# A change to a kernel

A Trainium2 kernel in raw Bass. Each change is traced through the code before it is run; then its result is given, and at the end why.

## The kernel

This version passes the check below. Parts that the changes do not touch are left out, as marked.

~~~python
from contextlib import ExitStack, contextmanager
import itertools
import numpy as np
import concourse.bass as bass
from concourse import mybir
def build_program(nc, t, out):
    f32, i32 = mybir.dt.float32, mybir.dt.int32
    ALU, ACT, AX = mybir.AluOpType, mybir.ActivationFunctionType, mybir.AxisListType
    ds = bass.ds
    P = 128
    N, D = t["x"].shape
    E, ED = t["edge_attr_16"].shape
    LAYERS = t["L1_gnn_W1"].shape[0]
    HEADS, DK = t["L0_gnn_rel_att"].shape[:2]
    J = 4
    CHUNK = J * P
    CHUNKS = -(-E // CHUNK)
    EP = CHUNKS * CHUNK
    WINDOWS = -(-N // P)
    NP = WINDOWS * P
    PAD_DST = NP - 1
    assert PAD_DST >= N
    STEPS = CHUNKS + WINDOWS - 1
    LAST = STEPS
    assert STEPS % 2 == 0 and CHUNKS % 4 == 0 and WINDOWS % 2 == 1
    RING = 7
    GROUP = 7
    assert CHUNKS % RING == 0 and WINDOWS % GROUP == 0
    FLAT = EP // P
    FH = J * HEADS
    AGGW = D + HEADS + 1
    COLS = D + HEADS + 1
# ... lines 33 to 44 left out
    N_STEP = LAST + 1
    N_AGG = LAST + 1
    ctx = ExitStack()
    with ctx:
        def sb(name, shape, dt=f32):
            return ctx.enter_context(nc.sbuf_tensor(name, shape, dt))
        def pb(name, shape, dt=f32):
            return ctx.enter_context(nc.psum_tensor(name, shape, dt))
        def sem(name):
# ... lines 54 to 60 stand in the diff
        kv_d = dram("kv_rows", (NP, 2 * D))
        tab_d = dram("node_rows", (2, NP, D))
        v_d = dram("value_rows_by_edge", (CHUNKS, P, J * D))
        score_d = dram("scores_by_edge", (EP * HEADS,))
        weight_d = dram("weights_by_edge", (EP * HEADS,))
        attr_sorted_d = dram("edge_attr_sorted", (EP, ED))
        gate_d = dram("gates_by_edge", (CHUNKS, P, J * D))
        words_d = dram("step_words_by_field", (5, 2 * P), i32)
        away_d = dram("distances_by_step", (2 * P, CHUNK))
# ... lines 70 to 77 left out
        scan_a = q_res[:, :, :].rearrange("p w d -> p (w d)")[:, 0:FLAT * HEADS]
        scan_b = sums[:, 0:FLAT * HEADS]
        rows = sb("rows", [P, RING * J * COLS])
# ... lines 81 to 83 left out
        ring = slots_of(rows[:, :])
        dst_rows = rows[:, 0:RING * CHUNK].rearrange("p (s e) -> p s e", s=RING)
        vals = rows[:, :].rearrange("p (s j k) -> p s j k", s=RING, j=J)
# ... lines 87 to 94 left out
        sum_words = early[0:1, 0:TURNS_ * SUM_WORDS].bitcast(i32).rearrange("a (i n) -> a i n", n=SUM_WORDS)
        row_words = early[0:1, TURNS_ * SUM_WORDS:TURNS_ * (SUM_WORDS + ROW_WORDS)].bitcast(i32)\
# ... lines 97 to 115 left out
        dst_flat = nodes[:, 2 * GROUP_WORDS:2 * GROUP_WORDS + FLAT]
# ... lines 117 to 119 left out
        part = sb("part", [P, 2, FH])
        group_nmr = sb("group_nmr", [P, GROUP])
# ... lines 122 to 131 stand in the diff
        same_next = dst_words[:, FLAT:2 * FLAT]
        from_left = dst_words[:, 2 * FLAT:3 * FLAT]
        from_right = dst_words[:, 3 * FLAT:4 * FLAT]
        sort_mine = rows[:, 0:FLAT]
# ... lines 136 to 142 stand in the diff
        edge_nb = sb("edge_nb", [P, 2])
        iota_f = sb("iota_f", [P, P])
# ... lines 145 to 148 left out
        last_i = early[0:1, 2 * CHUNKS:3 * CHUNKS].bitcast(i32)
        last_step = early[0:1, 3 * CHUNKS:4 * CHUNKS]
        free_at = sb("free_at", [1, CHUNKS], i32)
# ... lines 152 to 157 left out
        div_i = sb("div_i", [P, WINDOWS], i32)
        table_f = sb("table_f", [P, 3, 2])
        pos_f = sb("pos_f", [P, 3, 2])
        tabi = sb("tabi", [P, 2], i32)
        word = sb("word", [P, 5, 2], i32)
        chunk_of = sb("chunk_of", [P, 2], i32)
# ... lines 164 to 170 stand in the diff
        dinv = sb("dinv", [P, WINDOWS])
        group_stats = sb("group_stats", [P, GROUP, 6])
# ... lines 173 to 195 left out
        zeros = sb("zeros", [P, (EP - E) * ED // P])
# ... lines 197 to 209 left out
        consts_made = sem("consts_made")
        padded = sem("padded")
        padded_stored = sem("padded_stored")
# ... lines 213 to 257 left out
        sources_moved = sem("sources_moved")
        edges_moved = sem("edges_moved")
# ... lines 260 to 265 stand in the diff
        spilled = [sem(f"spilled{r}") for r in range(RING)]
        dst_row_landed = [sem(f"dst_row_landed{r}") for r in range(RING)]
# ... lines 268 to 277 left out
        segsum_ready = sem("segsum_ready")
# ... lines 279 to 284 left out
        gates_added = sem("gates_added")
# ... lines 286 to 313 left out
        L1_PASS = 2
        CONV_PASS = L1_PASS + LAYERS
        LIN_PASS = CONV_PASS + 2
        GATE_TURNS = CHUNKS // UNROLL
        assert CHUNKS % UNROLL == 0 and UNROLL % 2 == 0 and GATE_TURNS < LAST // UNROLL
        sum_no = lambda k: k - 1
        WORD_LOADS = 11
        N_ODD = LAST + 3
        onehot_no = lambda k, s: k * N_ONEHOT + s + (1 if isinstance(k, int) and k == 0 else N_ODD - N_ONEHOT + 1)\
            + (2 * (k - CONV_PASS) if isinstance(k, int) and k > CONV_PASS else 0)
        GROUPS = WINDOWS // GROUP
        def wait_alone(eng, name, semaphore, value):
            eng.wait_ge(semaphore, value).then_inc(waits_alone[name], 1)
        def one_before(value, count):
            return nc.s_assert_within(value - 1, 0, count - 2, skip_runtime_bounds_check_because="it is inside an If of value != 0")
        class Chain:
            def __init__(self, eng, semaphore, base=0):
                self.eng, self.sem, self.base, self.n = eng, semaphore, base, 0
            def __call__(self, ins, alone=False):
                ins.then_inc(self.sem, 1)
                self.n += 1
                if alone:
# ... lines 336 to 339 left out
        class StepRow:
            def __init__(self, rows, at):
                self.rows, self.at = rows, at
            def get(self, field, most, step=0):
                shift, mask = field
                value = (self.rows[self.at + step] >> shift) & mask
                return nc.s_assert_within(value, 0, most, skip_runtime_bounds_check_because="the table holds no more")
            def ends(self, step):
                return (self.rows[self.at + step] >> END_[0]) != 0
        def each_step(eng, name, body, after=None, buffers=2, behind=None, turns=(0, LAST // UNROLL)):
# ... lines 350 to 353 left out
            def make_turn(i):
                rows_, regs = load_rows(i * UNROLL)
                for n in range(UNROLL):
                    body(i * UNROLL + (n + 1), (n + 1) % buffers, i * (UNROLL // 2) + (n + 1) // 2, StepRow(rows_, n + 1 + BEFORE))
                    if behind is not None and n + 1 in behind:
                        turn_ = StepRow(rows_, UNROLL + BEFORE)
                        with eng.If(turn_.ends(-1 - UNROLL)):
                            behind[n + 1](turn_.get(GROUP_, GROUPS - 1, -1 - UNROLL))
                if after is not None:
                    after(i * UNROLL + UNROLL, StepRow(rows_, UNROLL + BEFORE))
                for r in regs:
                    eng.free_register(r)
# ... lines 366 to 371 left out
            if end - begin == 1:
                make_turn(begin)
            else:
                with engine_loop(eng, begin, end) as i:
                    make_turn(i)
        def engine_loop(eng, first, end):
            return eng.Fori(first, end)
        def each_turn(eng, name, table, columns, body, turns=(0, LAST // UNROLL)):
            def make_turn(i):
                regs = [eng.alloc_register(f"{name}_word{n}_{next(load_no)}") for n in range(columns.stop - columns.start)]
                eng.load(regs, table[0:1, ds(i, 1), columns].rearrange("a i n -> a (i n)"))
                body(i, [eng.snap(r, donate=True) for r in regs])
                for r in regs:
                    eng.free_register(r)
            begin, end = turns
            if end - begin == 1:
                make_turn(begin)
            else:
                with engine_loop(eng, begin, end) as i:
                    make_turn(i)
# ... lines 392 to 399 left out
        def up_to(value, most):
            return nc.s_assert_within(value, 0, most, skip_runtime_bounds_check_because="the table holds no more")
# ... lines 402 to 424 left out
        def is_first(s):
            return isinstance(s, int) and s == 0
        def if_unsorted(eng, name):
# ... lines 428 to 430 left out
            return eng.If(eng.snap(flag, min_val=0, max_val=EP) != 0)
        ATTR_SPLIT = next(q for q in range(128, 0, -1) if E % q == 0 and q % 16 == 0) if E % 16 == 0 else 1
        full = (E // FLAT)
        rest = E - full * FLAT
# ... lines 435 to 460 left out
        @block.sync
# ... lines 462 to 468 stand in the diff
                sp.dma_start(tile_[full:full + 1, 0:rest], t[name][full * FLAT:E].rearrange("(p i) -> p i", p=1))\
                    .then_inc(dst_loaded, 16)
            whole = (N // P) * P
            sp.dma_start(x_res[:, 0:N // P, :], t["x"][0:whole, :].rearrange("(w p) d -> p w d", p=P))\
# ... lines 473 to 480 stand in the diff
                sp.dma_start(dst, src).then_inc(params_loaded, 16)
            sp.wait_ge(padded_stored, 32)
            sp.wait_ge(consts_made, 3)
            flat_rows = dst_d.rearrange("(p i) -> p i", p=P)
            sp.dma_start(edge_nb[1:P, 0:1], flat_rows[0:P - 1, FLAT - 1:FLAT]).then_inc(nb_loaded, 16)
            sp.dma_start(edge_nb[0:P - 1, 1:2], flat_rows[1:P, 0:1]).then_inc(nb_loaded, 16)
            with if_unsorted(sp, "sp"):
                sp.wait_ge(attr_padded, 32)
                with sp.Fori(0, FLAT) as i:
                    wait_alone(sp, "sp", batches_moved, i + 1)
                    sp.dma_start(sort_attr, attr_d.rearrange("(p i) k -> p i k", p=P)[:, ds(i, 1), :]
# ... lines 492 to 498 stand in the diff
                sp.dma_start(edge_nb[1:P, 0:1], flat_rows[0:P - 1, FLAT - 1:FLAT]).then_inc(sort_reloaded, 16)
                sp.dma_start(edge_nb[0:P - 1, 1:2], flat_rows[1:P, 0:1]).then_inc(sort_reloaded, 16)
                sp.wait_ge(sort_reloaded, 64)
            sp.dma_start(last_f[0:1, :], dst_d.rearrange("(a c i) -> a c i", a=1, i=CHUNK)[:, :, CHUNK - 1])\
# ... lines 503 to 518 left out
            dst_by_chunk = dst_d.rearrange("(c a i) -> c a i", a=1, i=CHUNK)
# ... lines 520 to 522 left out
                sp.dma_start(by_chunk(score_d)[:, ds(turn * RING, RING), :], score[:, ds(turn * RING, RING), :])\
                    .then_inc(scores_stored, 16)
# ... lines 525 to 542 stand in the diff
                            .then_inc(dst_row_landed[r], 16)
                    if kind == "edges":
                        sp.dma_start(gates[:, r, :, :], gate_d[ds(c, 1)].rearrange("c p (j d) -> p (c j) d", d=D))\
                            .then_inc(gates_landed[r], 16)
                    if kind == "values":
# ... lines 548 to 552 left out
                def spill(c, r, turn):
                    wait_alone(sp, "sp", rows_landed[r], (turn + 1) * (16 * J))
                    sp.dma_start(v_d[ds(c, 1)].rearrange("c p (j d) -> p (c j) d", d=D),
                                 kv_rows[:, r, :, D:2 * D]).then_inc(spilled[r], 16)
                def follow(turn, r):
# ... lines 558 to 571 stand in the diff
                    fill(r, r)
                    if kind == "scores" and r >= 1:
                        tell_dst_row(r - 1, 0)
                    if kind == "scores" and r >= SPILL_LAG:
# ... lines 576 to 582 stand in the diff
                        if kind == "scores":
                            wait_alone(sp, "sp", read_sem, freed[early + r])
                            sp.wait_ge(spilled[r], turn * 16).then_inc(slot_free, 1)
                        elif gathers:
                            sp.wait_ge(read_sem, freed[early + r] + read_base).then_inc(slot_free, 1)
                        else:
                            wait_alone(sp, "sp", read_sem, freed[early + r] + read_base)
                        fill(turn * RING + r, r)
                        if kind == "values" and r == 0 and more:
                            load_weights(turn + 1, 1 - half)
                        if kind == "scores":
                            follow(turn, r)
                            if r == 1 and early:
# ... lines 596 to 610 stand in the diff
                        spill((TURNS - 1) * RING + r, r, TURNS - 1)
            def load_words():
# ... lines 613 to 630 left out
            chunk_pass(0, "scores", products_made, 0, also=load_words)
            for r in range(RING):
                sp.wait_ge(spilled[r], 16 * (CHUNKS // RING))
            sp.wait_ge(score_added, N_STEP)
            store_scores(TURNS - 2)
            store_scores(TURNS - 1)
# ... lines 637 to 647 left out
            def load_weights(turn, half):
                sp.dma_start(score[:, ds(turn * RING, RING), :], by_chunk(weight_d)[:, ds(turn * RING, RING), :])\
                    .then_inc(weights_loaded[half], 16)
            load_weights(0, 0)
            chunk_pass(1, "values", segsum_ready, 0, also=lambda: load_weights(1, 1))
            def layer_loads(l):
                one = lambda a: a[ds(l, 1)]
                sp.dma_start(w1[:, :], one(t["L1_gnn_W1"]).rearrange("l a b -> (l a) b")).then_inc(layer_weights, 16)
                sp.dma_start(w2[:, :], one(t["L1_gnn_W2"]).rearrange("l a b -> (l a) b")).then_inc(layer_weights, 16)
                sp.dma_start(b1_col[:, :], one(t["L1_gnn_b1"]).rearrange("l a -> a l")).then_inc(layer_weights, 16)
                for n, name in enumerate(("L1_gnn_b2", "L1_gnn_gamma", "L1_gnn_beta")):
# ... lines 659 to 675 stand in the diff
                           allow_small_or_imprecise_dtypes=True)
            nc.gpsimd.iota(node_id[:, :], [[P, WINDOWS + 1]], base=0, channel_multiplier=1,
# ... lines 678 to 689 left out
            nc.gpsimd.memset(ident[:, :], 0.0).then_inc(consts_made, 1)
            pool.wait_ge(consts_made, 2)
            nc.gpsimd.affine_select(out=ident[:, :], in_=ident[:, :], compare_op=ALU.not_equal, fill=1.0,
                                    base=0, pattern=[[-1, P]], channel_multiplier=1).then_inc(consts_made, 1)
            with if_unsorted(pool, "pool"):
                pool.sem_inc(batches_moved, 1)
# ... lines 696 to 712 stand in the diff
                pairs_before = 0 if first else (k - 1) * (CHUNKS // (2 * RING))
                gates_before = (k - L1_PASS) * (CHUNKS // RING)
                def tell_rows(r, turn):
                    if gated:
                        wait_alone(pool, "pool", gates_landed[r], (gates_before + turn + 1) * 16)
                    pool.wait_ge(rows_landed[r], (before + turn + 1) * (16 * J)).then_inc(rows_ready, 1)
                def body(c, n, pair):
                    half, r = divmod(n, RING)
                    turn = pair * 2 + half
                    if r == 0:
                        pool.wait_ge(idx_loaded[half], (pairs_before + pair + 1) * 16)
                    wait_alone(pool, "pool", slot_free, before * RING + c + 1)
# ... lines 725 to 731 stand in the diff
                        elif j == J - 2 and not is_first(c):
                            tell_rows((r - 1) % RING, turn if r >= 1 else turn - 1)
                each_chunk(pool, 2 * RING, body)
                for r in range(RING - 2 if first else RING - 1, RING):
                    tell_rows(r, CHUNKS // RING - 1)
# ... lines 737 to 740 left out
            gather_pass(0, kv_d)
# ... lines 742 to 744 left out
            for g in range(2):
                pool.indirect_dma_start(away_rows[:, g, :], None, dst_d.rearrange("(c e) -> c e", e=CHUNK),
                                        bass.IndirectOffsetOnAxis(ap=chunk_of[:, g:g + 1], axis=0)).then_inc(away_fetched, 16)
            wait_alone(pool, "pool", weights_loaded[0], 16)
            nc.gpsimd.memset(vals[:, :, :, D + HEADS:COLS], 1.0).then_inc(ones_set, 1)
            def weigh(c, n, pair):
                half, r = divmod(n, RING)
                if r == 0:
                    wait_alone(pool, "pool", weights_loaded[half], (pair + 1) * 16)
                wait_alone(pool, "pool", values_landed[r], (pair * 2 + half + 1) * 16)
# ... lines 755 to 760 left out
                        .to_broadcast([P, J, HEADS, DK]),
                    op=ALU.mult).then_inc(weighted, 1)
# ... lines 763 to 772 stand in the diff
            pe.wait_ge(consts_made, 3)
            pe.wait_ge(order_counted, 1)
            nc.tensor.matmul(ps_mm[1][:, 0:1], ones_row[:, :], sort_small[:, 0:1], start=True, stop=True)\
                .then_inc(order_summed, 1)
            with if_unsorted(pe, "pe"):
                pe.wait_ge(sort_tri_made, 1)
                with pe.Fori(0, NP) as i:
                    wait_alone(pe, "pe", sort_counted, i + 1)
                    nc.tensor.matmul(ps_mm[1][:, 0:1], sort_tri, sort_run[:, FLAT - 1:FLAT], start=True, stop=True)
                    nc.tensor.matmul(ps_mm[1][:, 1:2], ones_row[:, :], sort_run[:, FLAT - 1:FLAT], start=True, stop=True)\
# ... lines 783 to 795 left out
            def project(w, u):
                pe.wait_ge(h0t_ready, w + 1)
                if not (isinstance(w, int) and w < 2):
# ... lines 799 to 801 left out
            def turn_h0(w, u, turn):
                pe.wait_ge(h0_ready, w + 1)
                if not (isinstance(w, int) and w < 2):
# ... lines 805 to 822 left out
            def spread_with_gates(s, u, turn, row):
# ... lines 824 to 830 left out
                if isinstance(s, int) and s == CHUNKS:
# ... lines 832 to 873 left out
            def sum_weighted(slot, u, marked_by, marked):
                pe.wait_ge(marked_by, marked)
                for j in range(J):
                    last = nc.tensor.matmul(seg_four[u][:, 0:COLS], onehots[:, u, j, :], chunk_words(rows, slot, j * COLS, COLS),
                                            start=j == 0, stop=j == J - 1)
                last.then_inc(segsum_ready, 1)
            def attend_steps(i, words):
                marked = [pe.compute_val(i * UNROLL + (N_ONEHOT + 1 + n)) for n in range(1, UNROLL + 1)]
                with clamped(pe, words[5:5 + UNROLL], 1, CHUNKS) as counts:
                    for n in range(1, UNROLL + 1):
                        slot = up_to(words[n - 1], (RING - 1) * SLOT)
                        pe.wait_ge(weighted, counts[n - 1])
                        for j in range(J):
                            pe.lower_ap(chunk_words(rows, slot, j * COLS, COLS))
                        sum_weighted(slot, n % 4, onehot_ready, marked[n - 1])
                        part = {1: attend_turn, 2: attend_sum}.get(n)
# ... lines 890 to 898 left out
            with pe.Fori(0, LAYERS) as l:
# ... lines 900 to 913 left out
                def add_gates(slot, u, marked):
# ... lines 915 to 921 left out
                    last.then_inc(gates_added, 1)
                def sum_messages(u, told):
# ... lines 924 to 927 left out
                    last.then_inc(segsum_ready, 1)
# ... lines 929 to 939 left out
                def layer_steps(i, words, more):
# ... lines 941 to 945 left out
                    for n in range(1, UNROLL + 1):
# ... lines 947 to 953 left out
                        part = {1: layer_turn, 2: layer_hidden, 3: layer_sum}.get(n)
# ... lines 955 to 961 left out
            for i_conv in range(3):
# ... lines 963 to 980 left out
                def sum_rows(slot, u, marked):
# ... lines 982 to 985 left out
                    last.then_inc(segsum_ready, 1)
                pe.wait_ge(rows_ready, n_conv * CHUNKS + 1)
                sum_rows(0, 0, onehot_no(k, 0))
                def conv_steps(i, words):
# ... lines 990 to 992 left out
                    for n in range(1, UNROLL + 1):
# ... lines 994 to 998 left out
                        part = parts.get(n)
# ... lines 1000 to 1007 left out
        def _(act):
            act.sem_inc(node_t_ready, 1)
            act.wait_ge(consts_made, 2)
            for dst, src in loads_once()[FIRST_LOADS:]:
                act.dma_start(dst, src).then_inc(params_loaded, 16)
# ... lines 1013 to 1078 left out
            def store_group(n, g, table):
                wait_alone(act, "act", group_done, n * GROUPS + g + 1)
                act.dma_start(tab_d[ds(table, 1), ds(g * (GROUP * P), GROUP * P), :].rearrange("t (w p) d -> p (t w) d", p=P),
# ... lines 1082 to 1084 left out
            def store_out(g):
                act.wait_ge(group_done, sum_no(LIN_PASS) * GROUPS + g + 1)
                if isinstance(g, int) and g == GROUPS - 1:
# ... lines 1088 to 1130 left out
            with act.Fori(0, LAYERS) as l:
# ... lines 1132 to 1140 left out
                add_base = act.snap(l * N_STEP)
                def relu(u, added):
                    act.wait_ge(gates_added, added)
# ... lines 1144 to 1161 left out
            for i in range(3):
                k = CONV_PASS + i
                if i < 2:
                    store = lambda g: store_group(sum_no(k), g, (LAYERS + i + 1) % 2)
# ... lines 1166 to 1168 left out
                with engine_loop(act, 0, GROUPS - 1) as g:
                    copy_group(sum_no(k), g, copies)
                    store(g)
                copy_group(sum_no(k), GROUPS - 1, copies)
                store(GROUPS - 1)
        @block.vector
        def _(dve):
# ... lines 1176 to 1178 left out
            dve.wait_ge(consts_made, 3)
            OPS_ROOT = 13
            def inverse_root(do, y, x, add, v, t):
                do(V.tensor_scalar(v, x, add, None, ALU.add))
                do(V.tensor_single_scalar(t.bitcast(i32), v.bitcast(i32), 1, ALU.arith_shift_right))
                do(V.tensor_scalar(y.bitcast(i32), t.bitcast(i32), -1.0, float(0x5F3759DF), ALU.mult, ALU.add))
                do(V.tensor_scalar(v, v, -0.5, None, ALU.mult))
                for _ in range(3):
                    do(V.tensor_tensor(t, y, y, ALU.mult))
                    do(V.tensor_tensor(t, t, v, ALU.mult))
# ... lines 1189 to 1195 stand in the diff
                V.bn_stats(stats[:, ds(w, 1), :].rearrange("p w d -> p (w d)"),
                           x_res[:, ds(w, 1), :].rearrange("p w d -> p (w d)")).then_inc(stats_made, 1)
            dve.wait_ge(stats_made, WINDOWS)
            for w in range(WINDOWS):
                V.bn_aggr(mv[:, w, :], stats[:, w, :]).then_inc(stats_made, 1)
            dve.wait_ge(stats_made, 2 * WINDOWS)
            inverse_root(chain, rstd[:, :], mv[:, :, 1], EPS, root_all[:, 0, :], root_all[:, 1, :])
            V.scalar_tensor_tensor(nmr[:, :], mv[:, :, 0], -1.0, rstd[:, :], ALU.mult, ALU.mult).then_inc(ln_ready, 1)
            dve.wait_ge(padded, 2)
            dve.wait_ge(nb_loaded, 32)
            chain(V.tensor_tensor(sort_run[:, 1:FLAT], dst_flat[:, 0:FLAT - 1], dst_flat[:, 1:FLAT], ALU.is_gt))
            chain(V.tensor_tensor(sort_run[:, 0:1], edge_nb[:, 0:1], dst_flat[:, 0:1], ALU.is_gt))
            chain(V.tensor_reduce(sort_small[:, 0:1], sort_run, AX.X, ALU.add))
            dve.sem_inc(order_counted, 1)
            dve.wait_ge(order_summed, 1)
            V.tensor_copy(unsorted[:, :], ps_mm[1][0:1, 0:1]).then_inc(order_known, 1)
            with if_unsorted(dve, "dve"):
                node, below, ahead = sort_small[:, 1:2], sort_small[:, 2:3], sort_small[:, 3:4]
                own = Chain(dve, sort_chain)
                own(V.tensor_scalar(sort_tri, iota_f[:, :], node_id[:, 0:1], None, ALU.is_gt))
# ... lines 1216 to 1222 stand in the diff
                    own(V.tensor_tensor_scan(sort_run, sort_mine, zero_col[:, :].to_broadcast([P, FLAT]), 0.0,
                                             ALU.add, ALU.add), alone=True)
                    dve.sem_inc(sort_counted, 1)
                    wait_alone(dve, "dve", sort_summed, i + 1)
                    own(V.tensor_tensor(ahead, below, ps_mm[1][:, 0:1], ALU.add), alone=True)
                    own(V.tensor_tensor(below, below, ps_mm[1][:, 1:2], ALU.add), alone=True)
                    own(V.scalar_tensor_tensor(sort_run, sort_run, ahead, sort_mine, ALU.add, ALU.mult), alone=True)
                    own(V.tensor_tensor(sort_pos, sort_pos, sort_run, ALU.add), alone=True)
                    own(V.tensor_scalar(node, node, 1.0, None, ALU.add), alone=True)
                    assert own.n == OPS_NODE
# ... lines 1233 to 1242 stand in the diff
            chain(V.tensor_copy(last_i[:, :], last_f[:, :]))
            chain(V.tensor_single_scalar(last_i[:, :], last_i[:, :], P.bit_length() - 1, ALU.arith_shift_right))
# ... lines 1245 to 1247 left out
            for v, off in enumerate((0, 1, 1 - UNROLL)):
                chain(V.tensor_scalar(sid[:, v, :], step_id[:, :], float(off - BEFORE), None, ALU.add))
# ... lines 1250 to 1254 left out
            chain(V.tensor_scalar(cf[:, :, :], cnt[:, :, :], float(CHUNKS - 1), None, ALU.min))
            chain(V.tensor_tensor(wf[:, :, :], sid[:, :, :], cf[:, :, :], ALU.subtract))
            chain(V.tensor_scalar(wf[:, :, :], wf[:, :, :], float(WINDOWS), 0.0, ALU.min, ALU.max))
            def divide(x, by, quotient, remainder):
                assert all((n * (65536 // by + 1)) >> 16 == n // by for n in range(256))
                whole_i, whole = div_i[0:x.shape[0], 0:x.shape[1]], div[0:x.shape[0], 0:x.shape[1]]
                chain(V.tensor_scalar(whole_i, x, float(65536 // by + 1), None, ALU.mult))
# ... lines 1262 to 1265 left out
                chain(V.scalar_tensor_tensor(remainder, whole, -float(by), x, ALU.mult, ALU.add))
# ... lines 1267 to 1271 left out
            V.tensor_scalar(word[:, SUM_, :], wf[:, 0, :], float(AGGW), None, ALU.mult)
            V.tensor_scalar(word[:, SLOTS_, :], slot_f, float(SLOT), None, ALU.mult)
# ... lines 1274 to 1276 left out
            V.tensor_scalar(base_of[:, :], wf[:, 0, :], float(P), None, ALU.mult)
            V.tensor_copy(word[:, ENDED_, :], group_f).then_inc(words_made, 1)
            dve.wait_ge(words_made, 1)
            chain(V.scalar_tensor_tensor(end_f, end_f, float(1 << END_[0] - GROUP_[0]), group_f, ALU.mult, ALU.add))
            chain(V.scalar_tensor_tensor(end_f, end_f, float(1 << GROUP_[0] - WIN_[0]), wf[:, 0, :], ALU.mult, ALU.add))
            chain(V.scalar_tensor_tensor(end_f, end_f, float(1 << WIN_[0] - SLOT_[0]), slot_f, ALU.mult, ALU.add))
            chain(V.scalar_tensor_tensor(tabi[:, :], end_f, float(1 << SLOT_[0]), cf[:, 0, :], ALU.mult, ALU.add))
            dve.sem_inc(table_made, 1)
            dve.wait_ge(params_loaded, 16 * len(loads_once()))
            chain(V.tensor_scalar(pri[:, :], pri[:, :], float(DK) ** -0.5, None, ALU.mult))
# ... lines 1287 to 1300 left out
            def keep_qkv(w, b, turn):
                u = b % 2
                dve.wait_ge(qkv_ready, w + 1)
                if not (isinstance(turn, int) and turn == 0):
# ... lines 1305 to 1320 left out
            def add_scores(count, u, c):
                dve.wait_ge(partial_made, count)
                if not (isinstance(count, int) and count == 1):
                    dve.wait_ge(score_added, count - 1)
                mine = score[:, ds(c, 1), :].rearrange("p c k -> p (c k)")
                V.tensor_tensor(mine, mine, part[:, u, :], ALU.add).then_inc(score_added, 1)
            def score_step(s, u, turn, row):
# ... lines 1328 to 1341 left out
                V.tensor_reduce(part[:, u, :].rearrange("p (j h) -> p j h", j=J), prod.rearrange("p j (h d) -> p j h d", d=DK), AX.X, ALU.add)\
                    .then_inc(partial_made, 1)
            each_step(dve, "dve", score_step)
            add_scores(N_STEP, LAST % 2, CHUNKS - 1)
            dve.wait_ge(score_added, N_STEP)
            dve.wait_ge(nb_loaded, 32)
            chain(V.tensor_tensor(same_prev[:, 1:FLAT], dst_flat[:, 1:FLAT], dst_flat[:, 0:FLAT - 1], ALU.is_equal))
            chain(V.tensor_tensor(same_prev[:, 0:1], dst_flat[:, 0:1], edge_nb[:, 0:1], ALU.is_equal))
            chain(V.tensor_copy(same_next[:, 0:FLAT - 1], same_prev[:, 1:FLAT]))
            chain(V.tensor_tensor(same_next[:, FLAT - 1:FLAT], dst_flat[:, FLAT - 1:FLAT], edge_nb[:, 1:2], ALU.is_equal))
# ... lines 1352 to 1355 left out
            for n, whole in ((1, from_left[:, FLAT - 1:FLAT]), (3, from_right[:, 0:1])):
# ... lines 1357 to 1410 left out
            def sum_pass(k, start, finish, depth, halves=2):
# ... lines 1412 to 1415 left out
                dve.wait_ge(segsum_ready, base)
# ... lines 1417 to 1421 left out
                def steps_of(i, words):
                    upto = [dve.compute_val(i * UNROLL + base + n) for n in range(UNROLL + 2)]
                    for n in range(1, UNROLL + 1):
# ... lines 1425 to 1429 left out
                        dve.wait_ge(segsum_ready, upto[n])
# ... lines 1431 to 1502 left out
            def attend_steps(i, words):
                upto = [dve.compute_val(i * UNROLL + n) for n in range(1, UNROLL + 2)]
                for n in range(1, UNROLL + 1):
# ... lines 1506 to 1510 left out
                    dve.wait_ge(segsum_ready, upto[n - 1])
# ... lines 1512 to 1533 left out
            OPS_LAYER, OPS_RESIDUAL = OPS_STATISTICS + 4, 1 + OPS_NORM + 1
            with dve.Fori(0, LAYERS) as l:
# ... lines 1536 to 1542 left out
                def finish_layer(g):
# ... lines 1544 to 1558 left out
                    with dve.If(l == LAYERS - 1):
                        own = Chain(dve, residual_chain, g * OPS_RESIDUAL)
# ... lines 1561 to 1568 left out
            for i in range(3):
# ... lines 1570 to 1576 left out
                def finish_conv(g):
                    do = Chain(dve, group_chain[2 + i], g * OPS_CONV[i])
                    if i == 2:
                        V.tensor_tensor(of_half(x_res, g, 0), of_half(x_res, g, 0), summed(0), ALU.add)
                        V.tensor_tensor(of_half(x_res, g, 1), of_half(x_res, g, 1), summed(1), ALU.add).then_inc(node_finished, 1)
                        wait_alone(dve, "dve", node_finished, sum_no(k) * GROUPS + g + 2)
                        dve.sem_inc(group_done, 1)
                    else:
# ... lines 1585 to 1594 left out
                        else:
                            do(V.scalar_tensor_tensor(grp(x_res, g), grp(h_res, g), 0.0, grp(x_res, g), ALU.max, ALU.add),
                               alone=True)
# ... lines 1598 to 1619 left out
~~~

## The check

Each version is built for the chip and then run in the instruction-level simulator with its race detector on. The run must end, and the outputs must be finite and agree with the reference within bounds. A version can fail by a data race, a semaphore race, a deadlock, NaN or inf, wrong values, a read of memory that it has not written, or a refusal by the build. The simulator fills memory that was never written with NaN and refuses most reads of bytes that still belong to an earlier tile.

## Change 1, to the kernel above

~~~diff
--- before.py
+++ after.py
@@ -54,7 +54,7 @@
             return ctx.enter_context(nc.semaphore(name))
         def dram(name, shape, dt=f32):
             return nc.dram_tensor(name, shape, dt).ap()
-        src_d = dram("src_padded", (2, EP), i32)
+        src_d = dram("src_padded", (EP,), i32)
         attr_d = dram("edge_attr_padded", (EP, ED))
         dst_d = dram("dst_padded", (EP,))
         steps_d = dram("step_table_rows", (2 * P,), i32)
@@ -122,10 +122,12 @@
         group_rstd = sb("group_rstd", [P, GROUP])
         attr_t = sb("attr_t", [P, 2, P])
         idx = sb("idx", [P, 2, RING, J], i32)
+        idx_all = sb("idx_all", [P, CHUNKS * J], i32)
+        stats = idx_all[:, 0:WINDOWS * 6].bitcast(f32).rearrange("p (w k) -> p w k", k=6)
         ea_in = sb("ea_in", [P, 2, J * ED])
         agg_words = sums[:, :]
         int_flat = agg_words[:, 0:FLAT].bitcast(i32)
-        src_flat = agg_words[:, FLAT:3 * FLAT].bitcast(i32).rearrange("p (t i) -> p t i", t=2)
+        src_flat = agg_words[:, FLAT:2 * FLAT].bitcast(i32)
         cmp = agg_words[:, 3 * FLAT:3 * FLAT + CHUNKS]
         dst_words = rows[:, :]
         same_prev = dst_words[:, 0:FLAT]
@@ -136,7 +138,7 @@
         sort_run = rows[:, FLAT:2 * FLAT]
         sort_pos = rows[:, 2 * FLAT:3 * FLAT]
         sort_tri = msg[:, 0, 0, 0:P]
-        sort_src, sort_idx, sort_dst = idx[:, 0, 1, :], idx[:, 0, 0, :], part[:, 0, 0:1]
+        sort_src, sort_idx, sort_dst = idx[:, 0, 1, 0:1], idx[:, 0, 0, 0:1], part[:, 0, 0:1]
         sort_attr = ea_in[:, 0, 0:ED]
         sort_small = sb("sort_small", [P, 4])
         unsorted = sb("unsorted", [1, 1], i32)
@@ -164,7 +166,6 @@
         base_of = sb("base_of", [P, 2])
         steps = sb("steps", [1, 2 * P], i32)
         ones_row = sb("ones_row", [P, P])
-        stats = sb("stats", [P, WINDOWS, 6])
         mv = sb("mv", [P, WINDOWS, 2])
         rstd = sb("rstd", [P, WINDOWS])
         nmr = sb("nmr", [P, WINDOWS])
@@ -260,6 +261,7 @@
         batches_moved = sem("batches_moved")
         sort_reloaded = sem("sort_reloaded")
         idx_loaded = [sem("idx_loaded0"), sem("idx_loaded1")]
+        all_loaded = [sem("all_loaded0"), sem("all_loaded1")]
         rows_landed = [sem(f"rows_landed{r}") for r in range(RING)]
         gates_landed = [sem(f"gates_landed{r}") for r in range(RING)]
         values_landed = [sem(f"values_landed{r}") for r in range(RING)]
@@ -462,7 +464,7 @@
         def _(sp):
             sp.wait_ge(consts_made, 1)
             even = full - full % 16
-            for tile_, name in ((int_flat[:, :], "dst"), (src_flat[:, 0, :], "src")):
+            for tile_, name in ((int_flat[:, :], "dst"), (src_flat[:, :], "src")):
                 for a, b in ((0, even), (even, full)):
                     sp.dma_start(tile_[a:b, :], t[name][a * FLAT:b * FLAT].rearrange("(p i) -> p i", p=b - a))\
                         .then_inc(dst_loaded, 16)
@@ -473,8 +475,8 @@
                 .then_inc(x_loaded, 16)
             sp.wait_ge(cleared, 1)
             sp.dma_start(x_res[0:N - whole, N // P, :], t["x"][whole:N, :]).then_inc(x_loaded, 16)
-            sp.wait_ge(padded, 2)
-            sp.dma_start(src_d.rearrange("t (p i) -> p t i", p=P), src_flat[:, :, :]).then_inc(padded_stored, 16)
+            sp.wait_ge(padded, 1)
+            sp.dma_start(src_d.rearrange("(p i) -> p i", p=P), src_flat[:, :]).then_inc(padded_stored, 16)
             sp.dma_start(dst_d.rearrange("(p i) -> p i", p=P), dst_flat[:, :]).then_inc(padded_stored, 16)
             sp.wait_ge(consts_made, 2)
             for dst, src in loads_once()[:FIRST_LOADS]:
@@ -492,7 +494,7 @@
                                  .rearrange("p i k -> p (i k)")).then_inc(sort_attr_loaded, 16)
                 sp.wait_ge(sort_attr_loaded, 16 * FLAT)
                 sp.wait_ge(edges_moved, 32 * FLAT)
-                sp.wait_ge(sources_moved, 32 * FLAT)
+                sp.wait_ge(sources_moved, 16 * FLAT)
                 sp.dma_start(attr_d.rearrange("(q r) k -> q (r k)", q=P), attr_sorted_d.rearrange("(q r) k -> q (r k)", q=P))\
                     .then_inc(sort_reloaded, 16)
                 sp.dma_start(dst_flat[:, :], flat_rows).then_inc(sort_reloaded, 16)
@@ -525,18 +527,23 @@
             TURNS = CHUNKS // RING
             SPILL_LAG = 4
             assert LAST + 1 <= 255 and TURNS % 2 == 0 and TURNS >= 6 and 1 <= SPILL_LAG < RING
-            idx_by_turn = src_d.rearrange("t (g c p j) -> t g p c j", c=RING, p=P, j=J)
+            idx_by_turn = src_d.rearrange("(g c p j) -> g p c j", c=RING, p=P, j=J)
             def load_free(first, count):
                 regs = [sp.alloc_register(f"free_at{i}_{next(load_no)}") for i in range(count)]
                 sp.load(regs, free_at[0:1, ds(first, count)])
                 return [sp.snap(r, donate=True) & 255 for r in regs], regs
-            def chunk_pass(k, kind, read_sem, read_base, table=0, also=None):
+            def chunk_pass(k, kind, read_sem, read_base, also=None):
                 gathers = kind != "values"
                 before = 0 if kind == "scores" else (k - 1) * TURNS
                 gates_before = (k - L1_PASS) * TURNS
-                def load_idx(turn, half):
-                    sp.dma_start(idx[:, half, :, :], idx_by_turn[ds(table, 1), ds(turn, 1)].rearrange("t g p c j -> p (t g c) j"))\
+                def load_idx(turn, half, pair):
+                    if kind == "scores":
+                        wait_alone(sp, "sp", all_loaded[half], (pair + 1) * 16)
+                    sp.dma_start(idx[:, half, :, :].rearrange("p c j -> p (c j)"), idx_all[:, ds(turn * (RING * J), RING * J)])\
                         .then_inc(idx_loaded[half], 16)
+                def load_all(turn, half):
+                    sp.dma_start(idx_all[:, ds(turn * (RING * J), RING * J)].rearrange("p (c j) -> p c j", j=J),
+                                 idx_by_turn[ds(turn, 1)].rearrange("g p c j -> p (g c) j")).then_inc(all_loaded[half], 16)
                 def fill(c, r):
                     if kind == "scores":
                         sp.dma_start(dst_rows[:, r, :], dst_by_chunk[ds(c, 1), 0, :].broadcast_to([P, CHUNK]))\
@@ -558,14 +565,19 @@
                     tell_dst_row((r - 1) % RING, turn if r >= 1 else turn - 1)
                     back = r >= SPILL_LAG
                     spill(turn * RING + (r - SPILL_LAG), (r - SPILL_LAG) % RING, turn if back else turn - 1)
+                if kind == "scores":
+                    for turn in range(2):
+                        load_all(turn, turn)
                 if gathers:
-                    load_idx(0, 0)
+                    load_idx(0, 0, 0)
                 if kind in ("edges", "rows"):
                     wait_alone(sp, "sp", group_stored, (k - 1) * (16 * GROUPS))
                     wait_alone(sp, "sp", segsum_ready, N_STEP * sum_no(k))
                 wait_alone(sp, "sp", read_sem, read_base)
                 if gathers:
-                    load_idx(1, 1)
+                    load_idx(1, 1, 0)
+                if kind == "scores":
+                    load_all(2, 0)
                 for r in range(RING):
                     if gathers:
                         sp.sem_inc(slot_free, 1)
@@ -576,7 +588,7 @@
                         spill(r - SPILL_LAG, r - SPILL_LAG, 0)
                 if also is not None:
                     also()
-                def make_turn(turn, half, more=True):
+                def make_turn(turn, half, pair, more=True):
                     early = 0 if isinstance(turn, int) and turn == 1 else 1
                     freed, regs = load_free(turn * RING - (RING + early), RING + early)
                     for r in range(RING):
@@ -596,15 +608,17 @@
                                 wait_alone(sp, "sp", score_added, freed[0])
                                 store_scores(turn - 2)
                     if gathers and more:
-                        load_idx(turn + 1, 1 - half)
+                        if kind == "scores" and not (isinstance(turn, int) and turn + 2 >= TURNS):
+                            load_all(turn + 2, half)
+                        load_idx(turn + 1, 1 - half, pair + half)
                     for reg in regs:
                         sp.free_register(reg)
-                make_turn(1, 1)
+                make_turn(1, 1, 0)
                 with engine_loop(sp, 0, TURNS // 2 - 2) as i:
-                    make_turn(i * 2 + 2, 0)
-                    make_turn(i * 2 + 3, 1)
-                make_turn(TURNS - 2, 0)
-                make_turn(TURNS - 1, 1, more=False)
+                    make_turn(i * 2 + 2, 0, i + 1)
+                    make_turn(i * 2 + 3, 1, i + 1)
+                make_turn(TURNS - 2, 0, TURNS // 2 - 1)
+                make_turn(TURNS - 1, 1, TURNS // 2 - 1, more=False)
                 if kind == "scores":
                     tell_dst_row(RING - 1, TURNS - 1)
                     for r in range(RING - SPILL_LAG, RING):
@@ -659,17 +673,17 @@
                     sp.dma_start(b2_row[:, n, :], one(t[name]).broadcast_to([P, D])).then_inc(layer_weights, 16)
             with sp.Fori(0, LAYERS) as l:
                 k = l + L1_PASS
-                chunk_pass(k, "edges", gates_added, l * N_STEP, l & 1, also=lambda: layer_loads(l))
+                chunk_pass(k, "edges", gates_added, l * N_STEP, also=lambda: layer_loads(l))
             sp.wait_ge(gates_added, LAYERS * N_STEP)
             for n in range(3):
                 k = CONV_PASS + n
-                chunk_pass(k, "rows", segsum_ready, N_STEP * sum_no(k), (LAYERS + n) % 2)
+                chunk_pass(k, "rows", segsum_ready, N_STEP * sum_no(k))
             sp.wait_ge(out_stored, 16 * (GROUPS + 1))
         @block.gpsimd
         def _(pool):
             nc.gpsimd.memset(int_flat[:, :], PAD_DST)
             nc.gpsimd.memset(zeros[:, :], 0.0)
-            nc.gpsimd.memset(src_flat[:, :, :], 0).then_inc(consts_made, 1)
+            nc.gpsimd.memset(src_flat[:, :], 0).then_inc(consts_made, 1)
             nc.gpsimd.memset(x_res[:, N // P:WINDOWS, :], 0.0).then_inc(cleared, 1)
             nc.gpsimd.memset(edge_nb[:, :], -1.0)
             nc.gpsimd.iota(iota_f[:, :], [[1, P]], base=0, channel_multiplier=0,
@@ -696,17 +710,16 @@
                 with pool.Fori(0, FLAT) as i:
                     wait_alone(pool, "pool", sort_ready, i + 1)
                     wait_alone(pool, "pool", sort_attr_loaded, (i + 1) * 16)
-                    place = lambda n: bass.IndirectOffsetOnAxis(ap=sort_idx[:, n:n + 1], axis=0)
-                    sources = src_d.rearrange("t (e a) -> (t e) a", a=1)
-                    for n in range(2):
-                        pool.indirect_dma_start(sources, place(n), sort_src[:, n:n + 1], None).then_inc(sources_moved, 16)
-                    pool.indirect_dma_start(dst_d.rearrange("(e a) -> e a", a=1), place(0), sort_dst, None)\
+                    place = bass.IndirectOffsetOnAxis(ap=sort_idx, axis=0)
+                    pool.indirect_dma_start(src_d.rearrange("(e a) -> e a", a=1), place, sort_src, None)\
+                        .then_inc(sources_moved, 16)
+                    pool.indirect_dma_start(dst_d.rearrange("(e a) -> e a", a=1), place, sort_dst, None)\
                         .then_inc(edges_moved, 16)
-                    pool.indirect_dma_start(attr_sorted_d, place(0), sort_attr, None).then_inc(edges_moved, 16)
-                    wait_alone(pool, "pool", sources_moved, (i + 1) * 32)
+                    pool.indirect_dma_start(attr_sorted_d, place, sort_attr, None).then_inc(edges_moved, 16)
+                    wait_alone(pool, "pool", sources_moved, (i + 1) * 16)
                     wait_alone(pool, "pool", edges_moved, (i + 1) * 32)
                     pool.sem_inc(batches_moved, 1)
-            def gather_pass(k, table, gated=False):
+            def gather_pass(k, table, part_=0, gated=False):
                 first = isinstance(k, int) and k == 0
                 target = kv_rows if first else ring
                 before = 0 if first else (k - 1) * (CHUNKS // RING)
@@ -725,7 +738,8 @@
                     for j in range(J):
                         pool.indirect_dma_start(
                             target[:, r, j, :], None, table,
-                            bass.IndirectOffsetOnAxis(ap=idx[:, half, r, j:j + 1], axis=0)).then_inc(rows_landed[r], 16)
+                            bass.IndirectOffsetOnAxis(ap=idx[:, half, r, j:j + 1], axis=0),
+                            element_offset=part_ * (NP * D)).then_inc(rows_landed[r], 16)
                         if first:
                             if j == 0 and not (isinstance(c, int) and c < 2):
                                 tell_rows((r - 2) % RING, turn if r >= 2 else turn - 1)
@@ -763,10 +777,11 @@
             each_chunk(pool, 2 * RING, weigh)
             pool.wait_ge(weighted, CHUNKS)
             tables = tab_d.rearrange("t n d -> (t n) d")
-            with pool.Fori(0, LAYERS) as l:
-                gather_pass(l + L1_PASS, tables, gated=True)
+            with pool.Fori(0, LAYERS // 2) as two:
+                for n in range(2):
+                    gather_pass(two * 2 + (L1_PASS + n), tables, n, gated=True)
             for n in range(3):
-                gather_pass(CONV_PASS + n, tables)
+                gather_pass(CONV_PASS + n, tables, (LAYERS + n) % 2)
         @block.tensor
         def _(pe):
             pe.sem_inc(node_turned, 1)
@@ -1189,7 +1204,6 @@
                     do(V.scalar_tensor_tensor(y, t, 1.5, y, ALU.add, ALU.mult))
             dve.wait_ge(dst_loaded, 96)
             V.tensor_copy(dst_flat[:, :], int_flat[:, :]).then_inc(padded, 1)
-            V.tensor_scalar(src_flat[:, 1, :], src_flat[:, 0, :], float(NP), None, ALU.add).then_inc(padded, 1)
             dve.wait_ge(cleared, 1)
             dve.wait_ge(x_loaded, 32)
             with dve.Fori(0, WINDOWS) as w:
@@ -1216,7 +1230,7 @@
                 own(V.memset(sort_small[:, :], 0.0))
                 own(V.memset(sort_pos, -1.0))
                 dve.sem_inc(sort_tri_made, 1)
-                OPS_NODE, OPS_MOVE, began = 7, 4, own.n
+                OPS_NODE, OPS_MOVE, began = 7, 3, own.n
                 with dve.Fori(0, NP) as i:
                     own = Chain(dve, sort_chain, i * OPS_NODE + began)
                     own(V.tensor_scalar(sort_mine, dst_flat[:, :], node, None, ALU.is_equal), alone=True)
@@ -1233,10 +1247,9 @@
                 with dve.Fori(0, FLAT) as i:
                     wait_alone(dve, "dve", batches_moved, i + 1)
                     own = Chain(dve, sort_chain, i * OPS_MOVE + (began + NP * OPS_NODE))
-                    own(V.tensor_copy(sort_src[:, 0:2], src_flat[:, :, ds(i, 1)].rearrange("p t i -> p (t i)")), alone=True)
+                    own(V.tensor_copy(sort_src, src_flat[:, ds(i, 1)]), alone=True)
                     own(V.tensor_copy(sort_dst, dst_flat[:, ds(i, 1)]), alone=True)
-                    own(V.tensor_copy(sort_idx[:, 0:1], sort_pos[:, ds(i, 1)]), alone=True)
-                    own(V.tensor_scalar(sort_idx[:, 1:2], sort_pos[:, ds(i, 1)], float(EP), None, ALU.add), alone=True)
+                    own(V.tensor_copy(sort_idx, sort_pos[:, ds(i, 1)]), alone=True)
                     assert own.n == OPS_MOVE
                     dve.sem_inc(sort_ready, 1)
             dve.wait_ge(lasts_loaded, 16)
~~~

### Trace

1. Hunks in order.
 - `src_d` shrinks from `(2, EP)` to `(EP,)`.
 - New SBUF tile `idx_all` `[P, CHUNKS*J]` i32. `stats` becomes a float view of its first `WINDOWS*6` words, and the old `stats` tile goes.
 - `src_flat` becomes `[P, FLAT]`; `sort_src` and `sort_idx` become one column each.
 - New semaphores `all_loaded[0..1]`.
 - SP: the load of `src_flat` is renamed; `padded` is waited at 1 instead of 2; the store to `src_d` is flat; `sources_moved` is waited at `16 * FLAT`.
 - `chunk_pass` loses `table`. `load_idx` copies from `idx_all`, `load_all` fills `idx_all`, and `make_turn` takes `pair`. The layer and conv calls lose their table argument.
 - Pool: flat memset; one source scatter per batch; `gather_pass` takes `part_` through `element_offset`; the layer loop runs in pairs.
 - Vector: the `tensor_scalar` on `src_flat[:, 1, :]` with its `.then_inc(padded, 1)` is removed; `OPS_MOVE` is 3; the sort moves are reduced.

2. `src_d` and its users. The view `"(g c p j) -> g p c j"` places word (p, c, j) of turn g at `((g*7+c)*128+p)*4+j`, the same element as before for table 0. The sort path writes `src_d` through `"(e a) -> e a"` with indices below EP. Both views cover EP words, and no remaining printed user needs the second half. Sound.

3. Do `stats` and `idx_all` collide? `bn_stats` writes `stats`, `bn_aggr` reads it, and Vector waits `stats_made` at `2 * WINDOWS` inside the normalisation preamble or as printed: `dve.wait_ge(stats_made, 2 * WINDOWS)`. Only afterwards come `order_counted`, `order_summed` and `order_known`. SP's first `load_all` stands after SP's `if_unsorted`, whose flag is the result of that copy; its inner wait is left out. The reads of `stats` therefore lie before the DMA write, given that wait. The view needs `WINDOWS*6 <= CHUNKS*J`; the sizes are not printed. Growth is `CHUNKS*16` bytes less `WINDOWS*24`, a few KiB at most with the step count limited to 255.

4. `all_loaded` counts.
 - Start of the scores pass: `load_all(0,0)`, `load_all(1,1)`. `load_idx(0,0,0)` waits `all_loaded[0] >= 16`; `load_idx(1,1,0)` waits `all_loaded[1] >= 16`; then `load_all(2,0)`.
 - Turn 1: `load_all(3,1)`; `load_idx(2,0,1)` waits `all_loaded[0] >= 32`, met by turns 0 and 2.
 - Turn 2 (pair 1): `load_all(4,0)`; `load_idx(3,1,1)` waits `all_loaded[1] >= 32`.
 - Turn 3: `load_all(5,1)`; `load_idx(4,0,2)` waits 48 on `[0]`, filled by turns 0, 2, 4.
 - Last loop trip, `i = TURNS/2-3`: turns TURNS-4 and TURNS-3 load TURNS-2 and TURNS-1. Turn TURNS-2 loads nothing more and waits `(TURNS/2)*16` on `[1]`. Turn TURNS-1 has `more=False`.
 The Trainium skill's page on DMA warns that two DMAs in flight on one semaphore can fill each other's count. Here each new `load_all` on a half comes after the previous one on that half was waited, so no count is shared.

5. SBUF copy into `idx`. Both sides are `[P, 28]` i32 with partitions in dim 0. Later passes do not wait on `all_loaded`, but SP has waited for every turn in the scores pass. The halves are refilled at the same points and with the same `idx_loaded` increments as before, so Pool's `(pairs_before + pair + 1) * 16` still fits.

6. Sort path. The loop body makes one source scatter (+16) and two edge scatters (+32). Pool waits `(i+1)*16` and `(i+1)*32`; SP waits `16 * FLAT` and `32 * FLAT`. Vector's chained copies number three, equal to `OPS_MOVE = 3`. The counts agree.

7. Gathers. Layer `l = two*2 + n` reads part `n`, equal to the old `l & 1`. Conv n reads `(LAYERS + n) % 2`, as before; the offset `NP*D` is one table. `LAYERS // 2` needs an even LAYERS, whose value is not printed. The pass-0 call keeps `part_=0`. An odd LAYERS would omit one pass, but nothing printed decides it.

8. The removed increment of `padded`. Before, Vector made two increments: `V.tensor_copy(dst_flat[:, :], int_flat[:, :]).then_inc(padded, 1)` and the removed `tensor_scalar`. SP's wait went from 2 to 1. Is SP's wait of 1 enough for `src_flat`? Vector passes `dve.wait_ge(dst_loaded, 96)` before the copy, so the loads of both tiles have landed when `padded` reaches 1. The store is ordered.

9. Who else waits on `padded`? Vector itself, after `ln_ready`: `dve.wait_ge(padded, 2)`, followed by `dve.wait_ge(nb_loaded, 32)`. This line is in the printed kernel and no hunk changes it. After the change the semaphore gets exactly one increment from the printed lines, so its value is 1 and the wait needs 2.

10. Could a hidden line add the second increment? Vector's region from `dst_loaded` to this wait is fully visible, between the diff and the listing, and holds only the one copy. An increment by another engine would have made the old SP wait of 2 passable before one of Vector's two writes had finished, which the passing version would not survive. The old arithmetic of two producers and value 2 leaves no room for a third early one. The suspicion holds.

11. Followed onward: Vector stops before `dve.sem_inc(order_counted, 1)`. The tensor engine stops at `pe.wait_ge(order_counted, 1)`, so `order_summed` never comes and `order_known` is never raised. SP and Pool need that flag for their `if_unsorted`. The neighbour loads on `nb_loaded` do complete, but they do not help. No later instruction can raise `padded`.

12. Weighing. The stall is certain on every schedule and comes before `load_all`, the gathers and every new counter. The accesses ahead of it (`padded` at 1 on SP, the flat store, the `stats` view) are ordered. A refusal by the build would need sizes or rules not printed. The expected result is that Vector waits for ever on `padded >= 2`, with the other engines behind it.

Verdict before the run: it deadlocks (chance of passing: 3 in 100).

### Result

The version deadlocked.

~~~text
DeadlockException: Deadlock detected!
simulate(): machine quiescent with 10 timeline(s) still parked — deadlock:
  The program has branches, so an instruction said to be still to come may never run.
  Core 0: DVE is stuck at I-9657 (EventSemaphore, just before kernel.py:1220): padded (Sem102) is 1 and must be >= 2. Everything found on this core that adds to it has run; DVE I-9555 (TensorCopy, kernel.py:1206) is the last in program order.
  Core 0: PE is stuck at I-7022 (Matmult, kernel.py:790): order_counted (Sem147) is 0 and must be >= 1. DVE I-9664 (EventSemaphore, just before kernel.py:1225) would add 1, but comes 4 instructions after I-9657, where DVE is stuck.
  Core 0: SP is stuck at I-87 (TensorLoad, kernel.py:432): order_known (Sem149) is 0 and must be >= 1. DVE I-9666 (TensorCopy, kernel.py:1225) would add 1, but comes 5 instructions after I-9657, where DVE is stuck.
  Core 0: PL is stuck at I-2301 (TensorLoad, kernel.py:432): order_known (Sem149) is 0 and must be >= 1. DVE I-9666 (TensorCopy, kernel.py:1225) would add 1, but comes 5 instructions after I-9657, where DVE is stuck.
  Core 0: ACT is stuck at I-8815 (TensorCopy, kernel.py:1046): h0_turned (Sem136) is 0 and must be >= 1. PE I-7056 (Matmult, kernel.py:821) would add 1, but comes 21 instructions after I-7022, where PE is stuck; 4 more instructions would add to it.
~~~

## Trying a fix

Step 9 found this fault. DVE is parked at its own `padded` wait: the value is 1, the wait needs 2, and the copy at I-9555 is the last adder. The wait must count that one copy and remain, because the comparisons read `dst_flat`.

~~~diff
--- before.py
+++ after.py
@@ -1216,5 +1216,5 @@
             inverse_root(chain, rstd[:, :], mv[:, :, 1], EPS, root_all[:, 0, :], root_all[:, 1, :])
             V.scalar_tensor_tensor(nmr[:, :], mv[:, :, 0], -1.0, rstd[:, :], ALU.mult, ALU.mult).then_inc(ln_ready, 1)
-            dve.wait_ge(padded, 2)
+            dve.wait_ge(padded, 1)
             dve.wait_ge(nb_loaded, 32)
             chain(V.tensor_tensor(sort_run[:, 1:FLAT], dst_flat[:, 0:FLAT - 1], dst_flat[:, 1:FLAT], ALU.is_gt))
~~~

The one remaining increment satisfies both waits at 1, and the copy into `dst_flat` stays ordered before the comparisons. DVE can then raise `order_counted` and `order_known`, which frees the other engines. The new risk is what the stall hid: the `all_loaded` counts, the reuse of `stats` as `idx_all`, and the paired gathers with `element_offset`. The counts work out in the code, so a pass is likely. Chance of passing: 90 in 100.

The patched version passed the check.

The pass confirms that the single copy's increment is enough for both engines, and that the loads, counts and gathers behind the stall hold under this check; the patched version was not run on a chip. The result does not say whether the `if_unsorted` branches ran, so the shortened sort path is not proven by it alone. The patch cures the fault, adds no order and gives up no part of the change.

## Why change 1 failed

A wait above the total of all increments never passes; this follows from the code, and the Trainium skill's page on debugging hangs lists unsatisfiable semaphore waits among the usual causes. A chip would hang too (not run). Before the change the removed `tensor_scalar` supplied the second increment. The fix's sentence that this wait must remain is too strict. By the printed lines, SP issues the two loads that raise `nb_loaded` only after its own wait for `padded` at 1, so `dve.wait_ge(nb_loaded, 32)` already puts the copy before the `is_gt` operations. The lowered wait is harmless, and it names the order directly.

The trace in hindsight. The forecast of a deadlock was right. Step 9 decided it, by searching for every other waiter on `padded` after step 8 had cleared SP's; step 11 followed the stop through `order_counted` and `order_known` as the message does.

Step 10 partly argued about left-out lines, and too widely: an increment by another engine that is ordered after Vector's two would not have let SP pass early. The message closes that doubt, since everything found that adds to `padded` has run. Step 3 left open the unprinted inner wait of `if_unsorted`; the message shows SP's flag load waiting for `order_known`. Step 3 also left open whether `stats` fits in `idx_all`, and step 7 whether `LAYERS` is even. The failing run stopped too early to test the new loads and gathers, but the patched version keeps them and passes the check, which settles these doubts for the checker.

To carry over. When a change removes an instruction that carries a semaphore increment, list every wait on that semaphore on every engine, the producer's own later waits included, and compare each threshold with the new total.
